# A change to a kernel

A Trainium2 kernel in raw Bass. Each change is traced through the code before it is run; then its result is given, and at the end why.

## The inputs

The reference program's inputs, by name, type and shape:

~~~text
L0_attn_h: float32 [2, 1024, 512]
L0_attn_Wq_c: float32 [512, 128]
L0_attn_Wq_up: float32 [128, 2048]
L0_attn_Wk: float32 [512, 128]
L0_attn_Wv: float32 [512, 128]
L0_attn_W_comp: float32 [8192, 128]
L0_attn_q_norm_w: float32 [128]
L0_attn_k_norm_w: float32 [128]
L0_attn_sink: float32 [16]
L0_attn_Wg: float32 [4, 512, 512]
L0_attn_Wo: float32 [2048, 512]
L0_ffn_wq_gate: int32 [1408, 512]
L0_ffn_s_gate: float32 [1408]
L0_ffn_wq_up: int32 [1408, 512]
L0_ffn_s_up: float32 [1408]
L0_ffn_wq_down: int32 [512, 1408]
L0_ffn_s_down: float32 [512]
L0_c: float32 [2, 512]
L0_wmod: float32 [512, 3072]
~~~

## The kernel

This version passes the check below. Parts that the changes do not touch are left out, as marked.

~~~python
from collections import namedtuple
from contextlib import ExitStack
import concourse.bass as bass
from concourse import mybir
F32 = mybir.dt.float32
F32R = mybir.dt.float32r
U32 = mybir.dt.uint32
I32 = mybir.dt.int32
ALU = mybir.AluOpType
ACT = mybir.ActivationFunctionType
AX = mybir.AxisListType
P = 128
BATCH, SEQ, C = 2, 1024, 512
KC = C // P
TILES = BATCH * SEQ // P
TPB = SEQ // P
CHUNK = 4
CHUNKS = TILES // CHUNK
W = CHUNK * P
H, D, M = 16, 128, 16
HALF = 32
NB = SEQ // M
HG = 4
GPT = H // HG
GROUPS = TILES * GPT
UNROLL = 2 * GPT
CAP = 50.0
SCALE = float(D) ** -0.5
INTER = 512
HID = 1408
HB = HID // P
EARLY = 5
AHEAD_WEIGHTS = 2
PLACE = (1, 2, 0) + tuple(range(3, HB))
ZERO_POINT = 128.0
WB = 3 * C
PIECES = 8
PIECE = HB * WB // PIECES
CUTS = 6
EXACT_SQUARES = 4096.0 ** 2
LN_EPS, RMS_EPS = 1e-5, 1e-6
SINK_LIMIT = 88.0
R = P // 2
K_LOW, K_TAKE, K_INSIDE, K_CMASK = 0, R, 2 * R, 2 * R + 2 * P
SLIDE = NB - NB // TPB
K_PERSIST = K_CMASK + HG * (NB + SLIDE)
K_ROPE = K_PERSIST
K_IDENT = K_ROPE + TPB * P
K_ALL = K_IDENT + P
def since(value):
    return not isinstance(value, int) or value > 0
def token_rows(x, tile, half):
    first = tile * P + half * R
    rows = x[bass.ds(first, R), :] if not isinstance(tile, int) else x[first:first + R, :]
    return rows.rearrange("(n m) c -> m n c", m=M)
def half_rows(half):
    return slice(half * R, (half + 1) * R)
def build_program(nc, x_in, W_qkv, Wq_up, W_comp, q_w, k_w, sink, W_go,
                  wq_blocks, s_blocks, s_down, cond, wmod, table, out):
    with ExitStack() as whole:
        def sb(scope, name, shape, dt=F32):
            return scope.enter_context(nc.sbuf_tensor(name, shape, dt))
        banks = whole.enter_context(nc.psum_tensor("banks", [P, 8, 512], F32))
        bank = [banks[:, i] for i in range(8)]
        x_mid = nc.dram_tensor("x_mid", [TILES * P, C], F32, kind="Internal").ap()
        dram = lambda name, shape: nc.dram_tensor(name, shape, F32, kind="Internal").ap()
# ... lines 67 to 77 left out
        words_out = whole.enter_context(nc.semaphore("words_out"))
# ... lines 79 to 81 left out
        xs_in = [whole.enter_context(nc.semaphore(f"xs_in{slot}")) for slot in range(2)]
# ... lines 83 to 88 left out
        for name in ("stat", "var", "rs", "z_done", "tr_mm"):
            norm[name] = whole.enter_context(nc.semaphore("g_" + name))
        with ExitStack() as after:
            w_hi = sb(after, "w_hi", [P, HB, WB], F32R)
            w_lo = sb(after, "w_lo", [P, HB, WB], F32R)
            late_hT = sb(after, "hT_odd", [P, 2, KC, W], F32R)
            norm["hfull"] = sb(after, "hfull2", [P, W])
            gus = sb(after, "gus", [P, 2, 2, W], F32R)
            norm["hT"] = (sb(after, "hT_even", [P, 2, KC, W], F32R), late_hT)
        w_in = [whole.enter_context(nc.semaphore(f"w_in{h}")) for h in range(AHEAD_WEIGHTS)]
        norm["h_hi"], norm["h_lo"] = (whole.enter_context(nc.semaphore(n)) for n in ("g_h_hi", "g_h_lo"))
        hi_early = whole.enter_context(nc.semaphore("hi_early"))
# ... lines 101 to 127 left out
                def _(sp):
                    front.sync(sp)
                    attention.sync(sp)
                @block.scalar
                def _(act):
                    front.scalar(act)
                    attention.scalar(act)
                @block.vector
                def _(dve):
                    front.vector(dve)
                    attention.vector(dve)
                @block.gpsimd
                def _(pool):
                    front.gpsimd(pool)
                    attention.gpsimd(pool)
                @block.tensor
                def _(pe):
                    front.tensor(pe)
                    attention.tensor(pe)
# ... lines 147 to 152 left out
def semaphores(nc, scope, prefix=""):
    made = []
    def give_back():
        nc.clear_and_free_semaphores(made)
        nc.all_engine_barrier()
    scope.callback(give_back)
    def sem(name):
        made.append(nc.alloc_semaphore(prefix + name))
        return made[-1]
    return sem
RING = 8
SPLITS = 4
EARLY_SPLITS = 4
LAST_KEY = 4
SHARE = P // BATCH
STEPS = 16
UNIT_BANK = (2, 3, 6, 7)
UNIT_FREE = (7, 8, 11, 12)
KV = 2 * D
# ... lines 172 to 192 left out
def front_programs(sem, banks, bank, own, x_tok, W_qkv, W_comp, W_go, Wq_up, q_w, k_w, sink, cond, wmod,
# ... lines 194 to 203 left out
    TWO = 2 * KC * C
# ... lines 205 to 227 left out
    go_hi, go_lo, f_mm, f_hi, f_lo, cols_mm, gate_mm, gate_step, row_step, rows_done, cols_done = map(sem, (
        "go_hi", "go_lo", "f_mm", "f_hi", "f_lo", "cols_mm", "gate_mm", "gate_step", "row_step",
        "rows_done", "cols_done"))
# ... lines 231 to 233 left out
    def load_go(sp, n):
        if n >= 4:
            sp.wait_ge(go_lo, n - 3)
        sp.dma_start(go_raw[:, n % 4], W_go[:, n]).then_inc(ring_in[n % 4], 16)
    def load_rest(sp):
        for n in range(STEPS - HG, STEPS):
            load_go(sp, n)
    def stored(sp):
        sp.wait_ge(zero_stored, 16 * (2 * BATCH + 2))
        sp.wait_ge(q_stored, 16 * CHUNKS)
        sp.wait_ge(v_stored, 2 * 16 * CHUNKS)
        sp.wait_ge(k_stored, 16 * CHUNKS)
    def sync(sp):
        def load_x(c):
            slot = c % 2
            if c >= 2:
                sp.wait_ge(hT_mm, c - 1)
            for t in range(CHUNK):
                for half in range(2):
                    sp.dma_start(xs[half_rows(half), slot, t], token_rows(x_tok, c * CHUNK + t, half)
                                 ).then_inc((x_even, x_odd)[slot], 16)
        def load_comp(m):
            if m >= RING + EARLY_SPLITS:
                sp.wait_ge(comp_lo, m - RING - EARLY_SPLITS + 1)
            elif m >= RING:
                sp.wait_ge(comp_early, m - RING + 1)
            sp.dma_start(comp_raw[:, m % RING], W_comp[:, m * KC:(m + 1) * KC]).then_inc(comp_in[m % RING], 16)
# ... lines 261 to 313 left out
        def channels(c, b):
            act.wait_ge(hT_mm, c + 1)
            for k in range(KC):
                if c:
                    act.wait_ge(h_lo, KC * (c - 1) + k + 1)
                for out in (hT[:, 0, k, c * CHUNK:(c + 1) * CHUNK].rearrange("p t n -> p (t n)"), hfull[:, k]):
                    act.activation(out, bank[k][:], ACT.Identity, scale=modT[:, KC + k, b:b + 1],
                                   bias=modT[:, k, b:b + 1]).then_inc(h_hi, 1)
# ... lines 322 to 338 left out
        def store_query(c):
            act.wait_ge(q_lo, c + 1)
            act.dma_start(q_parts[c * CHUNK:(c + 1) * CHUNK].rearrange("t p a n -> p t a n"), q_out[:].bitcast(F32)
                          ).then_inc(q_stored, 16)
        def store_value(c):
            act.wait_ge(v_dlo, c + 1)
            act.wait_ge(v_lo, c + 1)
            for kind, first in enumerate((c * CHUNK + c // (CHUNKS // BATCH) + 1, c * CHUNK)):
                act.dma_start(v_parts[kind][first * P:(first + CHUNK) * P].rearrange("(t p) b n -> p t (b n)", p=P),
                              v_out[:, :, kind].rearrange("p t b n -> p t (b n)").bitcast(F32)).then_inc(v_stored, 16)
        def store_key(c, b):
            act.wait_ge(k_lo, c + 1)
            act.dma_start(k_parts[:, :, (c * CHUNK + b + 1) * P:((c + 1) * CHUNK + b + 1) * P],
                          k_out[:].rearrange("p a t n -> p a (t n)").bitcast(F32)).then_inc(k_stored, 16)
        def key(c):
            act.wait_ge(kT_mm, c + 1)
            if c:
                act.wait_ge(k_stored, 16 * c)
            act.activation(k_out[:, 0], bank[7][:].rearrange("p (t n) -> p t n", t=CHUNK),
                           ACT.Copy, scale=kqw[:, 0:1]).then_inc(k_hi, 1)
        def comp(m):
            act.wait_ge(comp_in[m % RING], 16 * (m // RING) + 16)
            if m >= SPLITS:
                act.wait_ge(comp_mm, m - SPLITS + 1)
            act.activation(comp_w[:, m % SPLITS, 0], comp_raw[:, m % RING], ACT.Copy).then_inc(comp_hi, 1)
        def go_high(n):
            act.wait_ge(ring_in[n % 4], 16 * (n // 4) + 32)
            if n >= 4:
                act.wait_ge(f_mm, n - 3)
            act.activation(go[:, n % 4, 0], go_raw[:, n % 4], ACT.Copy).then_inc(go_hi, 1)
        def fold_high(g):
            act.wait_ge(f_mm, 4 * (g + 1))
            if g == 0:
                act.wait_ge(comp_mm, M)
            for f in range(HG):
                act.activation(fold[:, g * HG + f, 0], bank[fold_bank(g) + f][:], ACT.Copy).then_inc(f_hi, 1)
# ... lines 375 to 404 left out
        def gate_row(n):
            act.wait_ge(gate_mm, n + 1)
            act.activation(gates[:, n], bank[4][:], ACT.Copy).then_inc(gate_out, 1)
# ... lines 408 to 471 left out
        def channels_low(c):
            for k in range(KC):
                dve.wait_ge(h_hi, 2 * (KC * c + k) + 2)
                at = hT[:, :, k, c * CHUNK:(c + 1) * CHUNK].rearrange("p a t n -> p a (t n)")
                dve.tensor_tensor(at[:, 1], hfull[:, k], at[:, 0].bitcast(F32), ALU.subtract).then_inc(h_lo, 1)
# ... lines 477 to 495 left out
        def key(c):
            dve.wait_ge(k_hi, c + 1)
            dve.scalar_tensor_tensor(k_out[:, 1], bank[7][:].rearrange("p (t n) -> p t n", t=CHUNK), kqw[:, 0:1],
                                     k_out[:, 0].bitcast(F32), ALU.mult, ALU.subtract).then_inc(k_lo, 1)
# ... lines 500 to 519 left out
        def comp(m):
            dve.wait_ge(comp_hi, m - EARLY_SPLITS + 1)
            dve.tensor_tensor(comp_w[:, m % SPLITS, 1], comp_raw[:, m % RING], comp_w[:, m % SPLITS, 0].bitcast(F32),
                              ALU.subtract).then_inc(comp_lo, 1)
        def go_low(n):
            dve.wait_ge(go_hi, n + 1)
            dve.tensor_tensor(go[:, n % 4, 1], go_raw[:, n % 4], go[:, n % 4, 0].bitcast(F32), ALU.subtract).then_inc(go_lo, 1)
        def fold_low(g):
            for f in range(HG):
                dve.wait_ge(f_hi, HG * g + f + 1)
                dve.tensor_tensor(fold[:, g * HG + f, 1], bank[fold_bank(g) + f][:], fold[:, g * HG + f, 0].bitcast(F32),
                                  ALU.subtract).then_inc(f_lo, 1)
# ... lines 532 to 568 left out
    def gpsimd(pool):
        pool.wait_ge(zeroed, 3)
        def inverse_deviation(c):
            pool.wait_ge(var_done, CHUNK * (c + 1))
            if c:
                pool.wait_ge(z_done, CHUNK * c)
            pool.tensor_scalar(rstd[:, :, 0], meanvar[:, :, 1], 1.0, LN_EPS, ALU.mult, ALU.add).then_inc(rstd_done, 1)
            pool.wait_ge(rstd_done, 2 * c + 1)
            pool.tensor_tensor(rstd[:, :, 0], rstd[:, :, 0], minus_half[:], ALU.pow).then_inc(rstd_done, 1)
        def key_value(c, b):
            pool.wait_ge(v_copied, c + 1)
            if c:
                pool.wait_ge(v_dlo, c)
            pool.tensor_tensor(v_less[:], v32[:, c * CHUNK + b + 1:(c + 1) * CHUNK + b + 1],
                               v32[:, c * CHUNK + b:(c + 1) * CHUNK + b], ALU.subtract).then_inc(v_diff, 1)
            pool.wait_ge(k_sum, c + 1)
            if c:
                pool.wait_ge(k_scaled, c)
            pool.tensor_scalar(kr[:], kss[:], 1.0 / D, RMS_EPS, ALU.mult, ALU.add).then_inc(k_rs, 1)
            pool.wait_ge(k_rs, 2 * c + 1)
            pool.tensor_tensor(kr[:], kr[:], minus_half[:], ALU.pow).then_inc(k_rs, 1)
            pool.wait_ge(k_scaled, c + 1)
            tile0 = (c % (TPB // CHUNK)) * CHUNK
            rope = rope_all[:, tile0 * P:(tile0 + CHUNK) * P].rearrange("p (t n) -> p t n", n=P)
            x = kn[:, c % 2]
            pool.tensor_tensor(ropa[:], x[:, :, 0:2 * HALF], rope[:, :, 0:2 * HALF], ALU.mult).then_inc(k_rope1, 1)
            pool.tensor_tensor(ropb[:, :, 0:HALF], x[:, :, HALF:2 * HALF],
                               rope[:, :, 2 * HALF:3 * HALF], ALU.mult).then_inc(k_rope1, 1)
            pool.tensor_tensor(ropb[:, :, HALF:], x[:, :, 0:HALF], rope[:, :, 3 * HALF:], ALU.mult).then_inc(k_rope1, 1)
            pool.wait_ge(k_rope1, 3 * c + 3)
            pool.tensor_tensor(x[:, :, 0:2 * HALF], ropa[:], ropb[:], ALU.add).then_inc(k_rope, 1)
        def comp(m):
            pool.wait_ge(comp_in[m], 16)
            pool.tensor_copy(comp_w[:, m, 0], comp_raw[:, m]).then_inc(comp_pool, 1)
            pool.wait_ge(comp_pool, m + 1)
            pool.tensor_tensor(comp_w[:, m, 1], comp_raw[:, m], comp_w[:, m, 0].bitcast(F32), ALU.subtract).then_inc(comp_early, 1)
        inverse_deviation(0)
        for i in range(CHUNKS + 1):
            if i + 1 < CHUNKS:
                inverse_deviation(i + 1)
            if i == 1:
                pool.wait_ge(cols_mm, 2)
            if 1 <= i < EARLY_SPLITS:
                comp(i - 1)
            if i == 1:
                pool.wait_ge(rope_in, 32)
            if i >= 1:
                key_value(i - 1, (i - 1) // (CHUNKS // BATCH))
            if i == EARLY_SPLITS - 1:
                comp(i)
        pool.wait_ge(ck_act, 2)
        pool.tensor_scalar(cs1[:, 1:2], cs1[:, 0:1], 1.0 / D, RMS_EPS, ALU.mult, ALU.add).then_inc(ck_pool, 1)
        pool.wait_ge(ck_pool, 1)
        pool.tensor_tensor(cs1[:, 1:2], cs1[:, 1:2], minus_half[:, 0:1], ALU.pow).then_inc(ck_pool, 1)
    def tensor(pe):
# ... lines 624 to 663 left out
        def columns(place, section):
            for q in range(KC):
                n = KC * place + q
                for k in range(KC):
                    last = pe.matmul(bank[7][:, 2 * n:2 * n + 2], section[:, k, q * P:(q + 1) * P], csil[:, k],
                                     start=(k == 0), stop=(k == KC - 1))
            return last
# ... lines 671 to 691 left out
        PER = R // M
# ... lines 693 to 723 left out
        def gate_rows(n, arrived, count):
            pe.wait_ge(arrived, count)
            for k in range(KC):
                last = pe.matmul(bank[4][:], silu_rows[:, k], mod_two[:, n, k], start=(k == 0), stop=(k == KC - 1))
            last.then_inc(gate_mm, 1)
# ... lines 729 to 761 left out
    def unit_high(act, f):
        act.wait_ge(unit_mm, f + 1)
        act.activation(fold[:, H - HG + f, 0], bank[UNIT_BANK[f]][:], ACT.Copy).then_inc(f_hi, 1)
    def unit_low(dve, f):
        dve.wait_ge(f_hi, H - HG + f + 1)
        dve.tensor_tensor(fold[:, H - HG + f, 1], bank[UNIT_BANK[f]][:], fold[:, H - HG + f, 0].bitcast(F32), ALU.subtract
                          ).then_inc(f_lo, 1)
    return Programs(sync, scalar, vector, gpsimd, tensor), Units(
        load_rest, stored, late_in, rope_in, sink_steps, up_lo, go_lo, f_lo, sd_done, unit, unit_high, unit_low)
def fold_bank(g):
    return 0 if g % 2 else 4
def repeat_rows(act, csil, silu_rows, done):
    for b in range(BATCH):
        last = act.activation(silu_rows[:, :, b * SHARE:(b + 1) * SHARE], csil[:, :, b:b + 1].broadcast_to([P, KC, SHARE]),
                              ACT.Copy)
    last.then_inc(done, 1)
# ... lines 778 to 789 left out
WG = HG * P
KEYS = NB + 3 * R
def attention_buffers(sb, scope):
    over_raw = dict(
        logits=([P, GPT, HG, NB + 1], F32), cs=([P, 2, HG, NB + 1], F32), prob=([P, GPT, HG, P + 1], F32), ws=([P, 2, HG], F32),
        wr=([P, 2, HG], F32), cmx=([P, 2, HG], F32), csm=([P, 2, HG], F32), crs=([P, 2, HG], F32),
        squares_w=([P, PIECES * CUTS], F32), flag=([P, 2], F32), ones=([P, P], F32), gap1=([P, 248], F32))
    over_go = dict(
        pp=([P, 2, 2, WG], F32R), both=([P, 2, 2, WG], F32R), aoT=([P, 2, 2, WG], F32R), y_t=([P, C], F32),
        x_t=([P, 2, C], F32), gap2=([P, C], F32))
    over_up = dict(v_st=([P, 2, 8, P], F32R))
    opening = dict(
        q_st=([P, 2, 2, P], F32R), rope_st=([P, 2, P], F32), k_st=([P, 2, 2, 2, KEYS], F32R),
        pc=([P, 2, HG * NB], F32), ss=([P, 2, HG], F32), rq=([P, 2, HG], F32), exponent=([P, HG], F32),
        epsilon=([P, HG], F32), qn=([P, 2, HG, D], F32), ropb2=([P, HG, 2 * HALF], F32), qT=([P, 2, 2, WG], F32R))
    made = {}
    for part in (over_raw, over_go, over_up, opening):
        for name, (shape, dt) in part.items():
            made[name] = sb(scope, name, shape, dt)
    return made
def attention_programs(sem, buffers, units, banks, bank, x_tok, x_mid, q_parts, k_parts, v_parts, ck_parts, ckq_parts, table, kons,
                       ident, low, wup, fold, sinkb, sink_e, ga, wq_blocks, wq_words, words_out, s_blocks, sg, arena, inexact,
                       xs_ffn, xs_in, norm, w_hi, w_lo, w_in, hi_early, modT2):
    HIGH, LOW = 0, 1
    (logits, cs, prob, ws, wr, cmx, csm, crs, squares_w, flag, ones, pp, both, aoT, y_t, x_t, pc, q_st, rope_st, k_st,
     v_st, ss, rq, exponent, epsilon, qn, ropb, qT) = (buffers[n] for n in (
         "logits cs prob ws wr cmx csm crs squares_w flag ones pp both aoT y_t x_t pc q_st rope_st k_st v_st "
         "ss rq exponent epsilon qn ropb2 qT").split())
    minus_zero = norm["minus_zero"]
    sq = arena[:, CHUNK * C:CHUNK * C + HG * D].rearrange("p (h d) -> p h d", h=HG)
    words = arena[:, 2 * EARLY * C - PIECE:]
    names = ("words_in w_squared flagged flag_mm consts q_mm q_sq q_ms q_rs q_sc q_r1 q_rope qT_mm qT_hi qT_lo "
             "sc_mm merged tanhed exped w_masked w_sum w_rec p_nrm p_nrm3 pT_mm p_hi p_lo pm_hi pm_lo "
             "c_log c_max c_sub c_exp c_sum c_rec c_nrm cT_mm cT_hi cT_lo "
             "cv_mm ao_hi ao_lo wp_mm y_st x_done").split()
    names += [f"{n}{slot}" for n in ("q_in", "rope_in", "k_in", "v_in", "x_in", "x_out") for slot in range(2)]
    s = {n: sem("a_" + n) for n in names}
    Q, T, O, Y = bank[4:8]
    T_COMP, T_PROBS = bank[2:4]
    S = banks[:, 0:2].rearrange("p b (u n) -> p (b u) n", n=KEYS)
    S_COMP, S_OLD, S_NEW, S_WINDOW = S[:, :, 0:NB], S[:, :, NB:NB + R], S[:, :, NB + P:NB + P + R], S[:, :, NB:NB + P]
    by_pair = lambda x: x.rearrange("p (a b n) -> p a b n", a=2, n=P)
    by_unit = lambda x: x.rearrange("p (a h n) -> p a h n", a=2, n=R)
    by_head = lambda x: x.rearrange("p (h a n) -> p a h n", a=2, n=R)
    BODIES = GROUPS // UNROLL
    FIRST_OF_BATCH = (0, BODIES // BATCH)
    EVERY = tuple(range(BODIES))
    PER = NB // TPB
    DEPTH = 6
    HALF_HEADS = HG // 2
    LENGTH = float(D) ** 0.5
    class At:
        def __init__(self, m, r, lag):
            self.m, self.c = m, r - lag
            self.slot, self.j = self.c % 2, self.c % GPT
            self.tile_slot = (self.c // GPT) % 2
            self.live = not isinstance(m, int) or 0 <= m * UNROLL + self.c < GROUPS
            self.starts_batch = isinstance(m, int) and m in FIRST_OF_BATCH and 0 <= self.c < GPT
            self.blocks = NB
            if isinstance(m, int) and not self.starts_batch:
                self.blocks = PER * ((m * UNROLL + self.c) // GPT % TPB + 1)
        def n(self, back=0, per=1):
            return self.m * (UNROLL * per) + (self.c + 1 - back) * per
        def tile(self):
            return self.m * (UNROLL // GPT) + self.c // GPT
        def tiles(self, back=0):
            return self.tile() + (1 - back)
        def loaded(self, per=16):
            return (self.m + self.c // UNROLL) * per + per
    def steps(engine, *operations, alone=(0,), after=None):
        def step(m, r):
            for lag, operation in operations:
                g = At(m, r, lag)
                if g.live:
                    operation(g)
        def body(m):
            for r in range(UNROLL):
                step(m, r)
        ends = list(alone[1:]) + [BODIES]
        for m, end in zip(alone, ends):
            body(m)
            if end > m + 1:
                with engine.Fori(m + 1, end) as later:
                    body(later)
        for r in range(DEPTH):
            step(BODIES, r)
            if after and r in after:
                after[r]()
    def opening(g, c):
        return g.starts_batch and g.m == 0 and g.c == c
    def wait(engine, name, count):
        if since(count):
            engine.wait_ge(s[name], count)
    def tensor(pe):
        def three(out, pairs, start=True, stop=True):
            n = len(pairs)
            for q, (lhs, rhs) in enumerate(pairs):
                for u, (a, b) in enumerate(((0, 0), (0, 1), (1, 0))):
                    last = pe.matmul(out, lhs[a], rhs[b], start=start and q == 0 and u == 0,
                                     stop=stop and q == n - 1 and u == 2)
            return last
        def query(g):
            if opening(g, 0):
                units.unit(pe, 0)
                pe.wait_ge(units.up_lo, 1)
                pe.wait_ge(units.f_lo, 2 * HG + 1)
            wait(pe, f"q_in{g.tile_slot}", g.loaded())
            wait(pe, "q_sc", g.n(1))
            cols = slice(g.j * WG, (g.j + 1) * WG)
            three(Q[:], [((q_st[:, g.tile_slot, 0], q_st[:, g.tile_slot, 1]), (wup[:, 0, cols], wup[:, 1, cols]))]
                  ).then_inc(s["q_mm"], 1)
            for c, f in ((0, 1), (1, 2), (3, 3)):
                if opening(g, c):
                    units.unit(pe, f)
        def transpose_query(g):
            wait(pe, "q_rope", g.n())
            wait(pe, "qT_lo", g.n(1))
            if opening(g, 0):
                pe.wait_ge(units.f_lo, 2 * HG + 2)
            heads = T[:].rearrange("p (a h n) -> p h a n", a=2, n=R)
            for h in range(HG):
                last = pe.transpose(heads[:, h], qn[:, g.slot, h], ident)
            last.then_inc(s["qT_mm"], 1)
        def scores(g):
            wait(pe, "qT_lo", g.n())
            wait(pe, f"k_in{g.tile_slot}", g.loaded(64))
            wait(pe, "tanhed", g.n(1))
            wait(pe, "c_log", g.n(1))
            if opening(g, 0):
                pe.wait_ge(units.f_lo, HG + 2)
            for u in range(HG):
                keys = k_st[:, g.tile_slot, u // 2]
                query_parts = [qT[:, g.slot, part, u * P:(u + 1) * P] for part in range(2)]
                last = three(S[:, u, 0:KEYS], [(query_parts, (keys[:, 0], keys[:, 1]))])
            last.then_inc(s["sc_mm"], 1)
        def transpose_probs(g):
            wait(pe, "p_nrm", g.n())
            wait(pe, "p_nrm3", g.n())
            wait(pe, "p_lo", g.n(1))
            if opening(g, 0):
                pe.wait_ge(units.f_lo, H - HG + 2)
            for h in range(HG):
                last = pe.transpose(T_PROBS[:, h * P:(h + 1) * P], prob[:, g.j, h, 0:P], ident)
            last.then_inc(s["pT_mm"], 1)
        def transpose_compressed(g):
            wait(pe, "c_nrm", g.n())
            wait(pe, "cT_lo", g.n(1))
            for pair in range(2):
                cols = slice(pair * P, (pair + 1) * P)
                last = pe.transpose(T_COMP[:, cols], pc[:, g.slot, cols], ident)
            last.then_inc(s["cT_mm"], 1)
        def window_values(g):
            wait(pe, f"v_in{g.tile_slot}", g.loaded(80))
            wait(pe, "p_lo", g.n())
            wait(pe, "ao_lo", g.n(1))
            if opening(g, 0):
                pe.wait_ge(units.f_lo, H - HG + 3)
            vs, ps = v_st[:, g.tile_slot], pp[:, g.slot]
            for half in range(2):
                cols = slice(half * WG // 2, (half + 1) * WG // 2)
                if not (g.starts_batch and half == 0):
                    three(O[:, cols], [((vs[:, 2 * half], vs[:, 2 * half + 1]), (ps[:, HIGH, cols], ps[:, LOW, cols]))],
                          start=half == int(g.starts_batch), stop=False)
        def other_values(g):
            wait(pe, "cT_lo", g.n())
            wait(pe, "pm_hi", g.n())
            wait(pe, "pm_lo", g.n())
            vs, ps = v_st[:, g.tile_slot], both[:, g.slot]
            for half in range(2):
                cols = slice(half * WG // 2, (half + 1) * WG // 2)
                last = three(O[:, cols], [((vs[:, 4 + 2 * half], vs[:, 5 + 2 * half]), (ps[:, HIGH, cols], ps[:, LOW, cols]))],
                             start=False, stop=half == 1)
            last.then_inc(s["cv_mm"], 1)
        def project(g, heads):
            for h in heads:
                head = g.j * HG + h
                lhs = [aoT[:, g.slot, part, h * P:(h + 1) * P] for part in range(2)]
                last = three(Y[:], [(lhs, (fold[:, head, 0], fold[:, head, 1]))],
                             start=(g.j == 0 and h == 0), stop=(g.j == GPT - 1 and h == HG - 1))
            return last
        def project_first(g):
            wait(pe, "ao_lo", g.n())
            if opening(g, 0):
                pe.wait_ge(units.f_lo, H)
            if g.j == 0:
                wait(pe, "y_st", g.tile())
            project(g, range(HALF_HEADS))
        def project_second(g):
            project(g, range(HALF_HEADS, HG)).then_inc(s["wp_mm"], 1)
        def first_transposes():
            wait(pe, "tanhed", GROUPS)
            wait(pe, "c_log", GROUPS)
            pe.wait_ge(norm["z_done"], CHUNK)
            for k in range(KC):
                for t in range(CHUNK):
                    last = pe.transpose(bank[k][:, t * P:(t + 1) * P], norm["z"][:, t, k * P:(k + 1) * P], ident)
                last.then_inc(norm["tr_mm"], 1)
            wait(pe, "consts", 7)
            wait(pe, "flagged", 3)
            wait(pe, "q_sc", GROUPS)
            pe.matmul(Q[:, 0:1], ones[:], flag[:, 1:2], start=True, stop=True).then_inc(s["flag_mm"], 1)
        steps(pe, (0, query), (3, transpose_probs), (2, scores), (3, transpose_compressed), (4, project_first),
              (4, project_second), (1, transpose_query), (3, window_values), (3, other_values), alone=EVERY,
              after={2: first_transposes})
    def scalar(act):
        def out_high(g):
            wait(act, "cv_mm", g.n())
            wait(act, "wp_mm", g.n(2))
            act.activation(by_head(aoT[:, g.slot, 0]), by_unit(O[:]), ACT.Copy).then_inc(s["ao_hi"], 1)
        def probs_high(g):
            if opening(g, 0):
                units.high(act, 3)
            wait(act, "pT_mm", g.n())
            wait(act, "cv_mm", g.n(2))
            act.activation(pp[:, g.slot, HIGH], T_PROBS[:], ACT.Copy).then_inc(s["p_hi"], 1)
        def compressed_high(g):
            wait(act, "cT_mm", g.n())
            wait(act, "cv_mm", g.n(2))
            for pair in range(2):
                last = act.activation(by_pair(both[R:P, g.slot, HIGH])[:, :, pair],
                                      T_COMP[half_rows(pair), 0:2 * P].rearrange("p (a n) -> p a n", n=P), ACT.Copy)
            last.then_inc(s["cT_hi"], 1)
        def squares(g):
            if opening(g, 0):
                units.high(act, 0)
            wait(act, "q_mm", g.n())
            wait(act, "q_ms", g.n(2))
            for h in range(HG):
                last = act.activation(sq[:, h], Q[:, h * D:(h + 1) * D], ACT.Square, accum_out=ss[:, g.slot, h:h + 1])
            last.then_inc(s["q_sq"], 1)
            if opening(g, 0):
                units.high(act, 1)
        def query_high(g):
            wait(act, "qT_mm", g.n())
            wait(act, "sc_mm", g.n(2))
            act.activation(qT[:, g.slot, 0], T[:], ACT.Copy).then_inc(s["qT_hi"], 1)
            if opening(g, 0):
                units.high(act, 2)
        def compressed_exp(g):
            wait(act, "c_sub", g.n())
            act.activation(cs[:, g.slot], cs[:, g.slot], ACT.Exp).then_inc(s["c_exp"], 1)
        def tanh(g):
            wait(act, "merged", g.n())
            wait(act, "pT_mm", g.n(GPT))
            act.activation(prob[:, g.j, :, 0:P], S_WINDOW, ACT.Tanh, scale=LENGTH * SCALE / CAP).then_inc(s["tanhed"], 1)
        def exp(g):
            wait(act, "tanhed", g.n())
            act.activation(prob[:, g.j, :, 0:P], prob[:, g.j, :, 0:P], ACT.Exp, scale=CAP).then_inc(s["exped"], 1)
        def over_sum(g):
            wait(act, "w_rec", g.n())
            for h in range(HG - 1):
                last = act.activation(prob[:, g.j, h, 0:P], prob[:, g.j, h, 0:P], ACT.Copy, scale=wr[:, g.slot, h:h + 1])
            last.then_inc(s["p_nrm"], 1)
        def load_words(m):
            act.dma_start(words.bitcast(I32), wq_blocks[:, bass.ds(m * PIECE, PIECE)]).then_inc(s["words_in"], 16)
            act.dma_start(wq_words[:, bass.ds(m * PIECE, PIECE)].bitcast(I32), wq_blocks[:, bass.ds(m * PIECE, PIECE)]
                          ).then_inc(words_out, 16)
        def weight_squares(g):
            if g.c == 0 and since(g.m):
                wait(act, "w_squared", CUTS * g.m)
                load_words(g.m)
            n = g.c - (UNROLL - CUTS)
            if n >= 0:
                if opening(g, UNROLL - CUTS):
                    wait(act, "consts", 7)
                wait(act, "words_in", 16 * g.m + 16)
                piece = words[:, n * (PIECE // CUTS):(n + 1) * (PIECE // CUTS)]
                act.activation(piece, piece.bitcast(I32), ACT.Square, bias=minus_zero[:, 0:1],
                               accum_out=squares_w[:, bass.ds(g.m * CUTS + n, 1)]).then_inc(s["w_squared"], 1)
        def first_channels():
            wait(act, "sc_mm", GROUPS)
            for k in range(KC):
                act.wait_ge(norm["tr_mm"], k + 1)
                if k:
                    act.wait_ge(norm["h_lo"], k)
                for out in (norm["hT"][0][:, 0, k], norm["hfull"][:]):
                    act.activation(out, bank[k][:], ACT.Identity, scale=modT2[:, KC + k, 0:1],
                                   bias=modT2[:, k, 0:1]).then_inc(norm["h_hi"], 1)
        load_words(0)
        steps(act, (4, out_high), (3, probs_high), (0, weight_squares), (0, squares), (3, compressed_high), (2, tanh), (2, exp),
              (1, query_high), (2, compressed_exp), (2, over_sum), after={3: first_channels})
    def vector(dve):
        def out_low(g):
            wait(dve, "ao_hi", g.n())
            dve.tensor_tensor(by_head(aoT[:, g.slot, 1]), by_unit(O[:]), by_head(aoT[:, g.slot, 0].bitcast(F32)), ALU.subtract).then_inc(s["ao_lo"], 1)
        def compressed_logits(g):
            wait(dve, "sc_mm", g.n())
            wait(dve, "c_sub", g.n(4))
            first = SLIDE if g.starts_batch else NB - g.blocks
            mask = kons[:, K_CMASK:K_PERSIST].rearrange("p (u n) -> p u n", u=HG)[:, :, first:first + g.blocks]
            dve.scalar_tensor_tensor(logits[:, g.j, :, 0:g.blocks], S_COMP[:, :, 0:g.blocks], LENGTH * SCALE, mask,
                                     ALU.mult, ALU.add).then_inc(s["c_log"], 1)
        def merge(g):
            take = kons[:, K_TAKE:K_TAKE + R].bitcast(U32).unsqueeze(1).broadcast_to([P, HG, R])
            dve.copy_predicated(S_OLD, take, S_NEW).then_inc(s["merged"], 1)
        def compressed_max(g):
            wait(dve, "c_log", g.n())
            wait(dve, "c_sub", g.n(2))
            dve.tensor_reduce(cmx[:, g.slot], logits[:, g.j], AX.X, ALU.max).then_inc(s["c_max"], 1)
        def probs_low(g):
            if opening(g, 0):
                units.low(dve, 3)
            wait(dve, "p_hi", g.n())
            dve.tensor_tensor(pp[:, g.slot, LOW], T_PROBS[:], pp[:, g.slot, HIGH].bitcast(F32), ALU.subtract
                              ).then_inc(s["p_lo"], 1)
        def compressed_low(g):
            wait(dve, "cT_hi", g.n())
            for pair in range(2):
                last = dve.tensor_tensor(by_pair(both[R:P, g.slot, LOW])[:, :, pair],
                                         T_COMP[half_rows(pair), 0:2 * P].rearrange("p (a n) -> p a n", n=P),
                                         by_pair(both[R:P, g.slot, HIGH].bitcast(F32))[:, :, pair], ALU.subtract)
            last.then_inc(s["cT_lo"], 1)
        def masked_low(g):
            wait(dve, "p_lo", g.n())
            dve.tensor_tensor(both[0:R, g.slot, LOW].rearrange("p (h n) -> p h n", n=R),
                              pp[0:R, g.slot, LOW].bitcast(F32).rearrange("p (h n) -> p h n", n=R),
                              low.unsqueeze(1).broadcast_to([R, WG // R, R]), ALU.mult).then_inc(s["pm_lo"], 1)
        def query_low(g):
            wait(dve, "qT_hi", g.n())
            dve.tensor_tensor(qT[:, g.slot, 1], T[:], qT[:, g.slot, 0].bitcast(F32), ALU.subtract).then_inc(s["qT_lo"], 1)
            if opening(g, 0):
                units.low(dve, 2)
        def scale_query(g):
            if opening(g, 0):
                units.low(dve, 0)
            wait(dve, "q_rs", g.n())
            wait(dve, "qT_mm", g.n(2))
            dve.tensor_tensor(qn[:, g.slot], Q[:].rearrange("p (h d) -> p h d", h=HG),
                              rq[:, g.slot].unsqueeze(2).broadcast_to([P, HG, D]), ALU.mult).then_inc(s["q_sc"], 1)
            if opening(g, 0):
                units.low(dve, 1)
        def compressed_sum(g):
            wait(dve, "c_exp", g.n())
            dve.tensor_reduce(csm[:, g.slot], cs[:, g.slot], AX.X, ALU.add).then_inc(s["c_sum"], 1)
            wait(dve, "c_sum", g.n())
            wait(dve, "c_nrm", g.n(2))
            dve.reciprocal(crs[:, g.slot], csm[:, g.slot]).then_inc(s["c_rec"], 1)
        def window_sum(g):
            wait(dve, "exped", g.n())
            if g.starts_batch:
                for half in range(2):
                    inside = kons[:, K_INSIDE + half * P:K_INSIDE + (half + 1) * P].unsqueeze(1).broadcast_to([P, 2, P])
                    inner = prob[:, g.j, 2 * half:2 * half + 2, 0:P]
                    dve.tensor_tensor(inner, inner, inside, ALU.mult).then_inc(s["w_masked"], 1)
                wait(dve, "w_masked", 2 * (g.c + 1 + GPT * FIRST_OF_BATCH.index(g.m)))
            dve.tensor_reduce(ws[:, g.slot], prob[:, g.j], AX.X, ALU.add).then_inc(s["w_sum"], 1)
            wait(dve, "w_sum", g.n())
            wait(dve, "p_nrm", g.n(2))
            wait(dve, "p_nrm3", g.n(2))
            dve.reciprocal(wr[:, g.slot], ws[:, g.slot]).then_inc(s["w_rec"], 1)
        def tile_out(g):
            if g.j == GPT - 1:
                wait(dve, "wp_mm", g.n())
                wait(dve, "x_done", g.tile())
                dve.tensor_tensor(y_t[:], Y[:], ga[:, bass.ds(g.tile() // TPB, 1), :].rearrange("p b c -> p (b c)"),
                                  ALU.mult).then_inc(s["y_st"], 1)
        dve.wait_ge(units.rope_in, 32)
        dve.wait_ge(units.sink_steps, 2)
        dve.wait_ge(units.go_lo, STEPS)
        dve.memset(exponent[:], -0.5).then_inc(s["consts"], 1)
        dve.memset(epsilon[:], D * RMS_EPS).then_inc(s["consts"], 1)
        for sums, sinks, at in ((logits, sinkb, NB), (prob, sink_e, P)):
            dve.tensor_copy(sums[:].rearrange("p g (a b) n -> p g a b n", a=2)[:, :, :, :, at],
                            sinks[:].rearrange("p (g b) -> p g b", b=2).unsqueeze(2).broadcast_to([P, GPT, 2, 2])
                            ).then_inc(s["consts"], 1)
        dve.memset(minus_zero[:], -ZERO_POINT).then_inc(s["consts"], 1)
        dve.memset(ones[:], 1.0).then_inc(s["consts"], 1)
        dve.memset(norm["minus_half"][:], -0.5).then_inc(s["consts"], 1)
        wait(dve, "consts", 7)
        def first_statistics():
            dve.wait_ge(xs_in[0], 16)
            for t in range(CHUNK):
                dve.bn_stats(norm["stats"][:, t], xs_ffn[:, 0, t]).then_inc(norm["stat"], 1)
            for t in range(CHUNK):
                dve.wait_ge(norm["stat"], t + 1)
                dve.bn_aggr(norm["meanvar"][:, t], norm["stats"][:, t]).then_inc(norm["var"], 1)
        def first_normal():
            dve.wait_ge(norm["rs"], 2)
            for t in range(CHUNK):
                dve.tensor_scalar(norm["z"][:, t], xs_ffn[:, 0, t], norm["meanvar"][:, t, 0:1], norm["rstd"][:, t:t + 1],
                                  ALU.subtract, ALU.mult).then_inc(norm["z_done"], 1)
        def first_flag():
            wait(dve, "w_squared", PIECES * CUTS)
            dve.tensor_reduce(flag[:, 0:1], squares_w[:], AX.X, ALU.max).then_inc(s["flagged"], 1)
            wait(dve, "flagged", 1)
            dve.tensor_scalar(flag[:, 0:1], flag[:, 0:1], EXACT_SQUARES, None, ALU.is_lt).then_inc(s["flagged"], 1)
            wait(dve, "flagged", 2)
            dve.tensor_scalar(flag[:, 1:2], flag[:, 0:1], -1.0, 1.0, ALU.mult, ALU.add).then_inc(s["flagged"], 1)
        def channel_low(k):
            dve.wait_ge(norm["h_hi"], 2 * k + 2)
            dve.tensor_tensor(norm["hT"][0][:, 1, k], norm["hfull"][:], norm["hT"][0][:, 0, k].bitcast(F32), ALU.subtract
                              ).then_inc(norm["h_lo"], 1)
        def first_low():
            for k in range(2):
                channel_low(k)
        def last_low():
            for k in range(2, KC):
                channel_low(k)
            wait(dve, "flag_mm", 1)
            dve.tensor_copy(inexact[:], Q[:, 0:1])
        def first_weights():
            wait(dve, "wp_mm", GROUPS - GPT + 1)
            for h in range(AHEAD_WEIGHTS):
                weight_high(dve, h, w_hi, w_lo, w_in).then_inc(hi_early, 1)
        steps(dve, (4, out_low), (5, tile_out), (3, probs_low), (2, compressed_logits), (2, merge), (3, masked_low),
              (3, compressed_low), (2, compressed_max), (2, window_sum), (0, scale_query), (1, query_low), (2, compressed_sum),
              alone=EVERY, after={0: first_flag, 1: first_statistics, 2: first_normal, 3: first_low, 4: last_low, 5: first_weights})
    def gpsimd(pool):
        def masked_high(g):
            wait(pool, "p_hi", g.n())
            pool.tensor_tensor(both[0:R, g.slot, HIGH].rearrange("p (h n) -> p h n", n=R),
                               pp[0:R, g.slot, HIGH].bitcast(F32).rearrange("p (h n) -> p h n", n=R),
                               low.unsqueeze(1).broadcast_to([R, WG // R, R]), ALU.mult).then_inc(s["pm_hi"], 1)
        def square_sum(g):
            wait(pool, "q_sq", g.n())
            wait(pool, "q_sc", g.n(2))
            pool.tensor_tensor(rq[:, g.slot], ss[:, g.slot], epsilon[:], ALU.add).then_inc(s["q_ms"], 1)
        def rsqrt(g):
            wait(pool, "q_ms", g.n())
            pool.tensor_tensor(rq[:, g.slot], rq[:, g.slot], exponent[:], ALU.pow).then_inc(s["q_rs"], 1)
        def compressed_less_max(g):
            wait(pool, "c_max", g.n())
            wait(pool, "c_sum", g.n(2))
            wait(pool, "c_nrm", g.n(2))
            pool.tensor_tensor(cs[:, g.slot], logits[:, g.j], cmx[:, g.slot].unsqueeze(2).broadcast_to([P, HG, NB + 1]),
                               ALU.subtract).then_inc(s["c_sub"], 1)
        def over(g, lo, n):
            return rope_st[:, g.tile_slot, lo:lo + n].unsqueeze(1).broadcast_to([P, HG, n])
        def rotate(g):
            wait(pool, "q_sc", g.n())
            wait(pool, "q_rope", g.n(1))
            wait(pool, f"rope_in{g.tile_slot}", g.loaded())
            x = qn[:, g.slot]
            pool.tensor_tensor(ropb[:, :, 0:HALF], x[:, :, HALF:2 * HALF], over(g, 2 * HALF, HALF),
                               ALU.mult).then_inc(s["q_r1"], 1)
            pool.tensor_tensor(ropb[:, :, HALF:], x[:, :, 0:HALF], over(g, 3 * HALF, HALF), ALU.mult).then_inc(s["q_r1"], 1)
        def rotate_rest(g):
            x = qn[:, g.slot]
            wait(pool, "q_r1", g.n(1, 3) + 2)
            pool.tensor_tensor(x[:, :, 0:2 * HALF], x[:, :, 0:2 * HALF], over(g, 0, 2 * HALF), ALU.mult).then_inc(s["q_r1"], 1)
            wait(pool, "q_r1", g.n(per=3))
            pool.tensor_tensor(x[:, :, 0:2 * HALF], x[:, :, 0:2 * HALF], ropb[:], ALU.add).then_inc(s["q_rope"], 1)
        def compressed_over_sum(g):
            wait(pool, "c_rec", g.n())
            wait(pool, "cT_mm", g.n(2))
            pool.tensor_tensor(pc[:, g.slot].rearrange("p (h n) -> p h n", h=HG), cs[:, g.slot, :, 0:NB],
                               crs[:, g.slot].unsqueeze(2).broadcast_to([P, HG, NB]), ALU.mult
                               ).then_inc(s["c_nrm"], 1)
        def over_sum_last(g):
            wait(pool, "w_rec", g.n())
            h = HG - 1
            pool.tensor_tensor(prob[:, g.j, h, 0:P], prob[:, g.j, h, 0:P], wr[:, g.slot, h:h + 1].broadcast_to([P, P]), ALU.mult
                               ).then_inc(s["p_nrm3"], 1)
        def add_tile(g):
            if g.j == GPT - 1:
                slot = g.tile_slot
                wait(pool, "y_st", g.tiles())
                wait(pool, f"x_in{slot}", g.loaded(32))
                pool.tensor_tensor(x_t[:, slot], x_t[:, slot], y_t[:], ALU.add).then_inc(s["x_done"], 1)
        wait(pool, "consts", 7)
        def first_deviation():
            pool.wait_ge(norm["var"], CHUNK)
            pool.tensor_scalar(norm["rstd"][:], norm["meanvar"][:, :, 1], 1.0, LN_EPS, ALU.mult, ALU.add).then_inc(norm["rs"], 1)
            pool.wait_ge(norm["rs"], 1)
            pool.tensor_tensor(norm["rstd"][:], norm["rstd"][:], norm["minus_half"][:], ALU.pow).then_inc(norm["rs"], 1)
        steps(pool, (3, masked_high), (0, square_sum), (0, rsqrt), (2, compressed_less_max), (5, add_tile),
              (2, over_sum_last), (0, rotate), (2, compressed_over_sum), (0, rotate_rest), after={1: first_deviation})
    def sync(sp):
        def free(name, count):
            if since(count):
                sp.wait_ge(s[name], count)
        def load_keys(t, slot):
            free("q_mm", GPT * (t - 1))
            sp.dma_start(q_st[:, slot].bitcast(F32), q_parts[bass.ds(t, 1)].rearrange("t p a n -> (t p) a n")
                         ).then_inc(s[f"q_in{slot}"], 16)
            free("q_rope", GPT * (t - 1))
            sp.dma_start(rope_st[:, slot], table[:, bass.ds(K_ROPE + (t % TPB) * P, P)]).then_inc(s[f"rope_in{slot}"], 16)
            free("sc_mm", GPT * (t - 1))
            for half in range(2):
                sp.dma_start(k_st[:, slot, half, :, NB:KEYS].bitcast(F32),
                             k_parts[:, :, bass.ds((t + t // TPB) * P + half * R, 3 * R)]).then_inc(s[f"k_in{slot}"], 16)
                sp.dma_start(k_st[:, slot, half, :, 0:NB].bitcast(F32),
                             ckq_parts[bass.ds(t // TPB, 1)].rearrange("t p a n -> (t p) a n")).then_inc(s[f"k_in{slot}"], 16)
        def load_values(t, slot):
            free("cv_mm", GPT * (t - 1))
            for half in range(2):
                sp.dma_start(v_st[:, slot, 2 * half:2 * half + 2].bitcast(F32),
                             v_parts[0][bass.ds((t + t // TPB) * P + half * R, P)]).then_inc(s[f"v_in{slot}"], 16)
            sp.dma_start(v_st[0:R, slot, 4:8].rearrange("p (h a) n -> p h (a n)", h=2).bitcast(F32),
                         v_parts[1][bass.ds(t * P, P)].rearrange("(h r) a n -> r h (a n)", h=2)).then_inc(s[f"v_in{slot}"], 16)
            for half in range(2):
                sp.dma_start(v_st[R:P, slot, 4 + 2 * half:6 + 2 * half].bitcast(F32),
                             ck_parts[bass.ds(t // TPB, 1), R:P].rearrange("t p a n -> (t p) a n")).then_inc(s[f"v_in{slot}"], 16)
        def load(t, slot):
            load_keys(t, slot)
            load_values(t, slot)
        def store(t, slot, nth):
            sp.wait_ge(s["x_done"], t + 1)
            for half in range(2):
                sp.dma_start(token_rows(x_mid, t, half), x_t[half_rows(half), slot]).then_inc(s[f"x_out{slot}"], 16)
            sp.wait_ge(s[f"x_out{slot}"], 2 * 16 * nth + 2 * 16)
        def load_x(t, slot):
            for half in range(2):
                sp.dma_start(x_t[half_rows(half), slot], token_rows(x_tok, t, half)).then_inc(s[f"x_in{slot}"], 16)
        units.stored(sp)
        for t in range(2):
            load_keys(t, t)
        units.load_rest(sp)
        sp.wait_ge(units.sd_done, 1)
        for t in range(2):
            load_values(t, t)
        sp.wait_ge(units.f_lo, H)
        for t in range(2):
            load_x(t, t)
        sp.dma_start(sg[:], s_blocks).then_inc(units.late_in, 16)
        load(2, 0)
        store(0, 0, 0)
        load_x(2, 0)
        load(3, 1)
        with sp.Fori(2, TILES // 2) as n:
            for slot in range(2):
                t = 2 * n + slot
                store(2 * n + (slot - 3), 1 - slot, n + (slot - 3) // 2)
                load_x(2 * n + (slot - 1), 1 - slot)
                load(t, slot)
        load_ffn_chunk(sp, x_mid, xs_ffn, xs_in, 0)
        for t in range(TILES - 3, TILES):
            store(t, t % 2, t // 2)
            if t == TILES - 3:
                load_x(TILES - 1, (TILES - 1) % 2)
                sp.wait_ge(words_out, 16 * PIECES)
                sp.wait_ge(s["q_mm"], GROUPS)
                for h in range(AHEAD_WEIGHTS):
                    load_weights(sp, h, w_lo, wq_words, w_in)
        sp.wait_ge(s["w_squared"], PIECES * CUTS)
        sp.wait_ge(s["q_sq"], GROUPS)
        load_ffn_chunk(sp, x_mid, xs_ffn, xs_in, 1)
        sp.wait_ge(units.late_in, 48)
    return Programs(sync, scalar, vector, gpsimd, tensor)
def load_ffn_chunk(sp, x_mid, xs, x_in, c):
    sp.dma_start(xs[:, c % 2], x_mid[c * W:(c + 1) * W, :].rearrange("(t p) c -> p t c", p=P)).then_inc(x_in[c % 2], 16)
def load_weights(sp, h, w_lo, wq_words, w_in):
    sp.dma_start(w_lo[:, PLACE[h]].bitcast(F32), wq_words[:, h * WB:(h + 1) * WB]).then_inc(w_in[h], 16)
def weight_high(engine, h, w_hi, w_lo, w_in):
    engine.wait_ge(w_in[h], 16)
    return engine.tensor_scalar(w_hi[:, PLACE[h]], w_lo[:, PLACE[h]].bitcast(I32), -ZERO_POINT, None, ALU.add)
def ffn_block(nc, scope, sb, bank, x_mid, out_tok, ident, arena, xs, x_in, wq_words, sg, row, modT, inexact,
              norm, w_hi, w_lo, w_in, hi_early, gus):
    sem = semaphores(nc, scope, "g_")
    parts = (w_hi, w_lo)
    XS = 2 * CHUNK * C
    gu = arena[:, XS:XS + 2 * W].rearrange("p (s w) -> p s w", s=2)
    z, stats, meanvar, rstd, minus_half, minus_zero = (norm[n] for n in (
        "z", "stats", "meanvar", "rstd", "minus_half", "minus_zero"))
    stat, var, rs, z_done, tr_mm = (norm[n] for n in ("stat", "var", "rs", "z_done", "tr_mm"))
    hfull, hT = norm["hfull"], norm["hT"]
    h_hi, h_lo = norm["h_hi"], norm["h_lo"]
    x_out = [sem("x_out0"), sem("x_out1")]
    hi_done, lo_done = sem("hi_done"), sem("lo_done")
    w_in = w_in + [sem(f"w_in{h}") for h in range(AHEAD_WEIGHTS, HB)]
    gu_mm, silued, gued, gu_hi, gu_lo, dn_mm, dn_tile, gu_last, y1, y2, y_pool = map(sem, (
        "gu_mm silued gued gu_hi gu_lo dn_mm dn_tile gu_last y1 y2 y_pool".split()))
    POOL_TILES = 2
    block = scope.enter_context(nc.Block())
    GU, Y = bank[0:4], bank[4:8]
    AHEAD = HB - KC
    LAST = (CHUNKS - 1) % 2
    def channel_bank(c, k):
        return GU[k] if c == 0 else GU[2 * ((HB * (c - 1) + AHEAD + k) % 2)]
    @block.sync
    def _(sp):
        for h in range(AHEAD_WEIGHTS, HB):
            load_weights(sp, h, w_lo, wq_words, w_in)
        for c in range(2, CHUNKS):
            slot = c % 2
            sp.wait_ge(y2, CHUNK * (c - 1))
            sp.dma_start(out_tok[(c - 2) * W:(c - 1) * W, :].rearrange("(t p) c -> p t c", p=P), xs[:, slot]
                         ).then_inc(x_out[slot], 16)
            sp.wait_ge(x_out[slot], 16 * (c // 2))
            load_ffn_chunk(sp, x_mid, xs, x_in, c)
        for c in range(CHUNKS - 2, CHUNKS):
            for t in range(CHUNK):
                if c == CHUNKS - 1 and t < POOL_TILES:
                    sp.wait_ge(y_pool, t + 1)
                elif c == CHUNKS - 1:
                    sp.wait_ge(y2, CHUNK * c + t - POOL_TILES + 1)
                else:
                    sp.wait_ge(y2, CHUNK * c + t + 1)
                sp.dma_start(out_tok[(c * CHUNK + t) * P:(c * CHUNK + t + 1) * P, :], xs[:, c % 2, t]
                             ).then_inc(x_out[c % 2], 16)
        for slot in range(2):
            sp.wait_ge(x_out[slot], 16 * (CHUNKS // 2 - 1 + CHUNK))
    @block.tensor
    def _(pe):
        def weights(h, passes):
            if h < AHEAD_WEIGHTS:
                pe.wait_ge(hi_early, h + 1)
            else:
                pe.wait_ge(hi_done, h - AHEAD_WEIGHTS + 1)
            if len(passes) == 3:
                pe.wait_ge(lo_done, h + 1)
        def down(c, h, passes):
            if (c, h) == (CHUNKS - 1, HB - 1):
                pe.wait_ge(gu_last, 1)
            else:
# ... lines 1395 to 1408 left out
        def transpose(c, k):
            pe.wait_ge(z_done, CHUNK * (c + 1))
            for t in range(CHUNK):
                last = pe.transpose(channel_bank(c, k)[:, t * P:(t + 1) * P], z[:, t, k * P:(k + 1) * P], ident)
            last.then_inc(tr_mm, 1)
# ... lines 1414 to 1458 left out
        def weight_parts(h):
            act.wait_ge(w_in[h], 16)
            act.activation(w_hi[:, PLACE[h]], w_lo[:, PLACE[h]].bitcast(I32), ACT.Identity, bias=minus_zero[:, 0:1]
                           ).then_inc(hi_done, 1)
# ... lines 1463 to 1507 left out
        def channels_low(c, k):
            dve.wait_ge(h_hi, 2 * (KC * c + k) + 2)
            dve.tensor_tensor(hT[c % 2][:, 1, k], hfull[:], hT[c % 2][:, 0, k].bitcast(F32), ALU.subtract
                              ).then_inc(h_lo, 1)
# ... lines 1512 to 1520 left out
        def add_tiles(c, tiles):
            for t in tiles:
                dve.wait_ge(y1, CHUNK * c + t + 1)
                dve.tensor_tensor(xs[:, c % 2, t], xs[:, c % 2, t], z[:, t], ALU.add).then_inc(y2, 1)
# ... lines 1525 to 1602 left out
_SMALL = ["L0_attn_q_norm_w", "L0_attn_k_norm_w"]
_LAST = ["L0_ffn_s_down", "L0_c"]
def _layouts(np, inputs):
    def contraction_first(w):
        return w.reshape(HB, P, KC, P).transpose(3, 0, 2, 1).reshape(P, HB, C)
# ... lines 1608 to 1622 left out
def kernel(**inputs):
# ... lines 1624 to 1634 left out
    for name, a in order:
        arrays[f"in_{name}"] = a
        args.append(nc.dram_tensor(f"in_{name}", a.shape, mybir.dt.from_np(a.dtype), kind="ExternalInput").ap())
    out = nc.dram_tensor("out", (BATCH, SEQ, C), F32, kind="ExternalOutput").ap()
# ... lines 1639 to 1642 left out
~~~

## The check

Each version is built for the chip and then run in the instruction-level simulator with its race detector on. The run must end, and the outputs must be finite and agree with the reference within bounds. A version can fail by a data race, a semaphore race, a deadlock, NaN or inf, wrong values, a read of memory that it has not written, or a refusal by the build. The simulator fills memory that was never written with NaN and refuses most reads of bytes that still belong to an earlier tile.

## Change 1, to the kernel above

~~~diff
--- before.py
+++ after.py
@@ -989,7 +989,7 @@
             wait(pe, "q_sc", GROUPS)
             pe.matmul(Q[:, 0:1], ones[:], flag[:, 1:2], start=True, stop=True).then_inc(s["flag_mm"], 1)
         steps(pe, (0, query), (3, transpose_probs), (2, scores), (3, transpose_compressed), (4, project_first),
-              (4, project_second), (1, transpose_query), (3, window_values), (3, other_values), alone=EVERY,
+              (1, transpose_query), (3, window_values), (4, project_second), (3, other_values), alone=EVERY,
               after={2: first_transposes})
     def scalar(act):
         def out_high(g):
@@ -1066,8 +1066,8 @@
                     act.activation(out, bank[k][:], ACT.Identity, scale=modT2[:, KC + k, 0:1],
                                    bias=modT2[:, k, 0:1]).then_inc(norm["h_hi"], 1)
         load_words(0)
-        steps(act, (4, out_high), (3, probs_high), (0, weight_squares), (0, squares), (3, compressed_high), (2, tanh), (2, exp),
-              (1, query_high), (2, compressed_exp), (2, over_sum), after={3: first_channels})
+        steps(act, (4, out_high), (3, probs_high), (0, squares), (3, compressed_high), (2, tanh), (2, exp), (0, weight_squares),
+              (1, query_high), (2, over_sum), (2, compressed_exp), after={3: first_channels})
     def vector(dve):
         def out_low(g):
             wait(dve, "ao_hi", g.n())
@@ -1191,7 +1191,7 @@
             wait(dve, "wp_mm", GROUPS - GPT + 1)
             for h in range(AHEAD_WEIGHTS):
                 weight_high(dve, h, w_hi, w_lo, w_in).then_inc(hi_early, 1)
-        steps(dve, (4, out_low), (5, tile_out), (3, probs_low), (2, compressed_logits), (2, merge), (3, masked_low),
+        steps(dve, (4, out_low), (5, tile_out), (3, probs_low), (3, masked_low), (2, compressed_logits), (2, merge),
               (3, compressed_low), (2, compressed_max), (2, window_sum), (0, scale_query), (1, query_low), (2, compressed_sum),
               alone=EVERY, after={0: first_flag, 1: first_statistics, 2: first_normal, 3: first_low, 4: last_low, 5: first_weights})
     def gpsimd(pool):
~~~

### Trace

1. Hunks.
- PE `steps`: `project_second` (lag 4; `aoT`, `fold`, bank 7, `wp_mm`) moves behind `transpose_query` (lag 1; bank 5, `qT_mm`) and `window_values` (lag 3; bank 6).
- ACT `steps`: `weight_squares` (lag 0; `words`, `squares_w`, `words_in`, `w_squared`) moves behind `exp`; `over_sum` (`prob`, `p_nrm`) now precedes `compressed_exp` (`cs`, `c_exp`).
- DVE `steps`: `masked_low` (`both[0:R, slot, LOW]`, `pm_lo`) moves in front of `compressed_logits` and `merge` (banks 0-1).

2. PE accumulation. Does `project_second` between `window_values` and `other_values` break the open group in O? O is bank 6 and Y is bank 7 by `Q, T, O, Y = bank[4:8]`. A start flag clears bits only in its own bank, as the Trainium skill states for PSUM; and `project_second` has h = 2, 3, so its start term `h == 0` is false. Both sums survive.

3. PE waits. `project_second` has none; now `window_values` puts `p_lo`, `ao_lo` and `v_in` ahead of `wp_mm`. Who needs `wp_mm`? At step r, `out_high` (group r-4) waits `g.n(2)`, group r-6, produced in PE step r-2. `tile_out` (group r-5) needs PE step r-1, where `window_values` handles group r-4 and needs `p_lo` from DVE step r-1, issued before DVE step r. No cycle. `transpose_query` at step r needs `q_rope` of group r-1, from Pool step r-1. First trip, step 4: `project_first(0)` waits `units.f_lo` 16; `units.low(dve, 3)` sits in `probs_low` at step 3.

4. Does any reader use an earlier PE increment as proof that projection r-4 is finished? `aoT` reuse waits `wp_mm` by name in `out_high`; Y reuse waits `y_st`, after `tile_out` waited `wp_mm`. `first_weights` waits `wp_mm` 61; that count now implies more PE work done than before, since it comes later in the step. `first_transposes` runs after the whole step r=2, including `window_values(63)` with `p_lo` and `other_values(63)` with `cT_lo` and `pm_lo`, so banks 2 and 3 have been drained.

5. ACT, `weight_squares`. Its waits travel with it: `consts` 7 at c=2, `words_in` 16m+16, and `w_squared` 6m before `load_words`. What lost the earlier `consts` wait? At step 2, `squares(2)`, `tanh(0)` and `exp(0)` now precede it. `squares(2)` waits `q_ms` 1, which Pool makes after its own `wait(pool, "consts", 7)`. `tanh(0)` waits `merged`, which DVE makes after `wait(dve, "consts", 7)`. The order holds.

6. Memory between `squares` and `weight_squares`: `sq` is arena elements 2048 to 2560; `words` begins at 5120 - 2112 = 3008. They do not meet. The load of FFN chunk 1 (2048 to 4096) waits both `w_squared` 48 and `q_sq` 64, so their swapped order does not matter. Middle trip m=3: c=0 waits `w_squared` 18 and loads, c=2 waits `words_in` 64. In the tail, m=BODIES with c=0..5 gives a non-live lag-0 group, so nothing is added.

7. ACT, `over_sum` before `compressed_exp`. Does `w_rec` depend on this group's `c_exp`? `window_sum` needs `exped`, `w_sum` and `p_nrm`/`p_nrm3` of two groups back; on DVE it precedes `compressed_sum`, the only DVE wait on `c_exp`. Earlier DVE items of step r wait on `ao_hi`, `wp_mm`, `x_done`, `p_hi`, `p_lo`, `sc_mm`, `cT_hi` and `c_max` inputs, all of them upstream of this pair. `p_nrm3` of group r-4 comes from Pool step r-2, whose `over_sum_last` precedes its `c_rec` wait. ACT then issues `compressed_exp`, needing `c_sub`; Pool makes it after `masked_high`, `square_sum` and `rsqrt`, fed by `p_hi` and `q_sq` issued earlier. No loop. `prob` and `cs` are separate tensors.

8. Pool after that: `over_sum_last` needs `w_rec`; `rotate` needs `q_sc`, on DVE behind `window_sum`; `compressed_over_sum` needs `c_rec`, behind `c_exp`. `query_high(r-1)` on ACT needs `qT_mm`, whose `q_rope` is from Pool step r-1, so it does not wait for Pool step r.

9. DVE, `masked_low`. Its read of `pp` LOW keeps `wait(dve, "p_lo", g.n())` behind `probs_low`. Its write of `both` must follow `other_values` of group g-2: `probs_low` waited `p_hi`, and `probs_high` waited `cv_mm` `g.n(2)`. For the first group the storage overlays `go`; `p_hi` follows `pT_mm`, issued on PE after `units.unit(pe, 3)` in step 3, and the Trainium skill has matmuls complete in program order.

10. `merge` has no wait of its own. `compressed_logits`, with `sc_mm`, still stands directly before it; `tanh` waits `merged`, so banks 0-1 see DVE then ACT. `compressed_max` keeps its `c_log` wait. No operand changes, so legality and space are untouched.

11. Weighing: the moves carry all their waits, and no wait cycle or unordered access appears. The riskiest is `over_sum` ahead of `compressed_exp`, closed by DVE's `window_sum` preceding `compressed_sum`. Hidden parts of the units and front remain a small uncertainty. The forecast is a pass.

Verdict before the run: it passes the check (chance of passing: 91 in 100).

### Result

The version passed the check. It also gave the right result on a Trainium2 chip.

## Why change 1 passed

A near version failed with a data race:

~~~text
PsumBankConflict: PSUM bank conflict (core 0): PE WRITE(banks) and the earlier DVE WRITE(banks) both use PSUM bank 0, partitions 0-31, and nothing orders them: the earlier instruction is DVE instruction #175 and engine PE is only synchronized with DVE instructions through #173.
Prior Instruction I-1674 : DVE CopyPredicated out=[dt.float32@banks_set+64:[[4096, 128], [256, 4], [1, 64]]] in=[dt.uint32@kons_set+64:[[864, 128], [0, 4], [1, 64]], dt.float32@banks_set+192:[[4096, 128], [256, 4], [1, 64]]]  update:S[a_merged]++1
[cut]
~~~

From that version to this one:

~~~diff
--- before.py
+++ after.py
@@ -1192,5 +1192,5 @@
             for h in range(AHEAD_WEIGHTS):
                 weight_high(dve, h, w_hi, w_lo, w_in).then_inc(hi_early, 1)
-        steps(dve, (4, out_low), (5, tile_out), (3, probs_low), (3, masked_low), (2, merge), (2, compressed_logits),
+        steps(dve, (4, out_low), (5, tile_out), (3, probs_low), (3, masked_low), (2, compressed_logits), (2, merge),
               (3, compressed_low), (2, compressed_max), (2, window_sum), (0, scale_query), (1, query_low), (2, compressed_sum),
               alone=EVERY, after={0: first_flag, 1: first_statistics, 2: first_normal, 3: first_low, 4: last_low, 5: first_weights})
~~~

The place most easily broken is `merge`, which rewrites `S_OLD` from `S_NEW` in banks 0 and 1 and contains no wait. The order of the vector list protects it: `(2, compressed_logits), (2, merge)`. `compressed_logits` opens with `wait(dve, "sc_mm", g.n())`, so the in-order vector queue cannot reach `merge` before `scores` of that group has finished. The next `scores` is held by `wait(pe, "tanhed", g.n(1))` and `wait(pe, "c_log", g.n(1))`; `tanh` waits `merged`, so PE's next write follows `merge`.

The near version swaps just those two entries. Nothing then orders `merge` with `scores` of its own group; PE's waits cover only the group before. The message fits: the earlier CopyPredicated, DVE instruction #175, updates `a_merged` and writes at offset 64 (`S_OLD`, NB = 64), reading at 192 (`S_NEW`, NB + P = 192). PE, writing bank 0, is synchronized only through #173. The group is not named; likely `merge` ran ahead of its own `scores`.

The order comes from the code. The Trainium skill's PSUM page gives the bank rule: two engines on one bank and quadrant must be kept apart. The near version on a chip: not run.

The trace in hindsight. Step 10 decided it: `merge` has no wait, and `compressed_logits` with `sc_mm` "still stands directly before it". It left out the other half, the `tanhed` and `c_log` waits in `scores`. Recounted: 61 = 64 - 4 + 1, `words` at 5120 - 2112 = 3008, `w_squared` 18 and `words_in` 64 at m=3. Step 11 ranked `over_sum` ahead of `compressed_exp` as riskiest; the near version points to `merge` instead. Step 9's overlay on `go` and step 6's place of `xs` in the arena rest partly on left-out lines. The pass settles the doubts about wait cycles in steps 3, 7 and 8.

To carry over. When entries of an engine's step list are reordered, look for an operation with no wait of its own, name the earlier entry whose wait it borrows, and check that this entry still comes first and that the next writer of the PSUM bank waits for the operation.
